# A change to a kernel

A Trainium2 kernel in raw Bass. Each change is traced through the code before it is run; then its result is given, and at the end why.

## The inputs

The reference program's inputs, by name, type and shape:

~~~text
x: float32 [32, 64, 1024]
itok_B_0_23: int32 [32]
itok_B_0_7: int32 [32]
L0_cond_W: float32 [1024, 1024]
L0_cond_b: float32 [1024]
L0_cond_lora_As: float32 [32, 1024, 16]
L0_cond_lora_Bs: float32 [32, 16, 1024]
L0_attn_wq: float32 [1024, 4096]
L0_attn_wk: float32 [1024, 1024]
L0_attn_wv: float32 [1024, 1024]
L0_attn_wo: float32 [4096, 1024]
L0_cond2_W: float32 [1024, 1024]
L0_cond2_Wr: float32 [8, 1024]
L0_cond2_A: float32 [8, 16, 1024]
L0_cond2_B: float32 [8, 1024, 16]
L0_ffn_base_w: float32 [1024, 1024]
L0_ffn_base_b: float32 [1024]
L0_ffn_A: float32 [64, 1024]
L0_ffn_B: float32 [16, 1024, 64]
L0_ffn_router_w: float32 [16, 1024]
~~~

## The kernel

This version passes the check below. Parts that the changes do not touch are left out, as marked.

~~~python
from contextlib import ExitStack
import numpy as np
import concourse.bass as bass
from concourse import mybir
F32 = mybir.dt.float32
F32R = mybir.dt.float32r
I32 = mybir.dt.int32
U32 = mybir.dt.uint32
ALU = mybir.AluOpType
ACT = mybir.ActivationFunctionType
AX = mybir.AxisListType
P = 128
D = 1024
KC = D // P
# ... lines 15 to 19 left out
TT = TOK // NT
# ... lines 21 to 56 left out
T_WO = len(W1_ORDER)
T_AR = T_WO + OKB * KC
# ... lines 59 to 91 left out
def build(nc, x, ids1, ids2, b1, A1, B1, wq, wk, wv, wo, W2, B2, Wf, bf, arf, wr2, tw, consts,
          gates_d, m_d, c2_d, o_d, ws_d, out):
    assert D == TOK and KC == TB
    with ExitStack() as ctx:
# ... lines 96 to 221 left out
        prod = sem("prod")
# ... lines 223 to 225 left out
        cb_sum = sem("cb_sum")
# ... lines 227 to 233 left out
        ws_out = sem("w_sums_out")
# ... lines 235 to 253 left out
        l_hi = sem("lora_hi")
        l_lo = sem("lora_lo")
# ... lines 256 to 260 left out
        c2_lo = sem("c2_lo")
        rexp = sem("route_exp")
        gates_in_sb = sem("gates_tok")
        hg_in = sem("hg_in")
        hf_in = sem("hf_in")
        g_prod = sem("g_prod")
        g_hi = sem("g_hi")
        g_split = sem("g_split")
        held = {e.engine: sem(f"held_{n}") for n, e in (("sp", nc.sync), ("pe", nc.tensor))}
        ident = CT[:, C_ID:C_ID + P]
        iota = CT[:, C_IOTA:C_IOTA + EF]
        block = ctx.enter_context(nc.Block())
        def view(t, n, lo=0, hi=None):
            v = t.rearrange("p (n m) -> p n m", n=n)
            return v[:, :, lo:hi] if hi is not None else v
        def hold(eng):
            eng.sem_inc(held[eng.engine], 1)
        def m_all_out(eng):
            for r in range(4):
                eng.wait_ge(m_out[r], 16 * (KC // 4 + (r == 0)))
        def chunk_of(tensors, k, t=None):
            a = (k % 4) * TOK + (0 if t is None else t * NT)
            return tensors[k // 4][:, a:a + (TOK if t is None else NT)]
        def o_lows(s, tensors=None):
            return (OLP if tensors is None else tensors)[2 * s:2 * s + 2]
        def tile_no(hf, i):
            return hf * T_N + i
        def pool_no(hf, i):
            return hf * T_POOL + i
        def dve_no(hf, i):
            return hf * T_DVE + i - T_POOL
        def raw_count(hf, i):
            loaded = [n for h in range(hf + 1) for n in range(i + 1 if h == hf else T_N)
                      if n != T_AR and n % 2 == i % 2]
            return 16 * len(loaded)
        def pair_no(hf, g, qd):
            return (hf * NKV + g) * QUADS + qd
        def q_done(n, i):
            return n * 7 + i + 1
        def quad_at(n, k):
            return n * 7 + k + 1
        def pair_count(n, h):
            gg, qd = divmod(n, QUADS)
            if h == 0 and gg >= NKV:
                return 16 * (4 * NKV + 3 * (gg - NKV) + 1 + qd)
            return 16 * (4 * gg + 2 + qd)
        def rotated_at(gg, qd, i):
            return 10 * gg + (0, 2, 6)[qd] + i + 1
        def qbase(hf):
            return hf * Q_N
# ... lines 311 to 319 stand in the diff
            return (i + 1) % 2
        def v_cols(t, m):
            return VX[t][:, m * 2 * P:(m + 1) * 2 * P].rearrange("p (s b k) -> p b s k", s=2, b=2)
        def o_lo_at(hf, kb, i):
            return (hf * OKB + kb) * 16 - 4 * (2 * hf + min(kb, 2)) + i + 1
        def o_parts(kb, m):
            if kb + 1 == OKB:
                return range(0)
            if kb == 0:
                return range((0, 4, 7, 10, 13)[m - 11], (4, 7, 10, 13, 16)[m - 11]) if m >= 11 else range(0)
            return range(2 * (m - 8), 2 * (m - 7)) if m >= 8 else range(0)
        def wo_q(kb, j, t):
            if kb == 0 and j < 2:
                return Q_WO + 2 * t + j
            return Q_WO + (kb * KC + j) * TT + t
        def wo_order(kb):
            jt = [(j, t) for j in range(KC) for t in range(TT)]
            return [(0, 0), (1, 0), (0, 1), (1, 1)] + jt[4:] if kb == 0 else jt
        @block.sync
        def _(sp):
            for t in range(TT):
                sp.sem_inc(out_done[t], 16)
            sp.dma_start(CT[:], consts).then_inc(ident_in, 16)
            sp.dma_start(ES[:], arf).then_inc(small_in, 16)
            def load_wf(t, k):
                a = k * D + t * NT
                sp.dma_start(X1[:, a:a + NT], Wf[:, a:a + NT]).then_inc(wf_in[t][k], 16)
            def load_w2(i):
                sp.dma_start(view(RAW[fold_buf(i)][:], KC),
                             W2.rearrange("(k p) n -> p k n", p=P)[:, :, i * P:(i + 1) * P]
                             ).then_inc(fold_in[fold_buf(i)], 16)
            load_w2(0)
            for k in range(KC):
                load_wf(0, k)
            load_w2(1)
            for k in range(KC):
                load_wf(1, k)
            sp.dma_start(view(AR32[:], KC, M_AF, M_AR), view(wr2, KC)).then_inc(const_in, 16)
            sp.dma_start(B1C[:], b1).then_inc(const_in, 16)
            sp.dma_start(BFC[:], bf).then_inc(const_in, 16)
            sp.dma_start(ID1[:], ids1.rearrange("(a b) -> a b", a=1)).then_inc(const_in, 16)
            for s in range(2):
                sp.dma_start(LID[s * SEQ:(s + 1) * SEQ, :],
                             ids2[s:s + 1, :].to_broadcast([SEQ, HALVES * TB])).then_inc(const_in, 16)
            def adapter(hf, n):
                return sp.value_load(ID1[0:1, hf * (BATCH // HALVES) + n:hf * (BATCH // HALVES) + n + 1],
                                     min_val=0, max_val=SLOTS - 1)
            def load_a1(hf, lo=0, hi=TT * SPT):
                for n in range(lo, hi):
                    t, n8 = n // SPT, n % SPT
# ... lines 370 to 376 left out
                                 ).then_inc(x_in[t][k], 16)
            def load_tile(hf, i, src):
                sp.dma_start(RAW[i % 2][:] if i < T_WO or i >= T_AR else view(RAW[i % 2][:], KC), src
                             ).then_inc(raw_in[i % 2], 16)
            for i in range(2, KC + 3):
                if i == 3:
                    load_x(0, 0)
                if 5 <= i <= KC:
                    sp.wait_ge(const_in, 16 * 6)
                    sp.wait_ge(fold_taken, 4)
                    load_a1(0, 4 * (i - 5), 4 * (i - 5) + 4)
                sp.wait_ge(fold_w, i - 1)
                sp.wait_ge(fold_prod, 3 * (i - 2) + 1)
                if i < KC:
                    load_w2(i)
                elif i == KC:
                    sp.dma_start(RAW[fold_buf(i)][:], B2).then_inc(fold_in[fold_buf(i)], 16)
                else:
                    load_tile(0, i - KC - 1, tw[TW_W + W1_ORDER[i - KC - 1][0]])
            def load_w1(hf, n):
                if n >= 2:
                    sp.wait_ge(w_lo, pool_no(hf, n - 2) + 1)
                elif hf:
                    sp.wait_ge(w_lo_d, dve_no(hf - 1, T_N - 2 + n) + 1)
                load_tile(hf, n, tw[TW_W + W1_ORDER[n][0]])
            def load_b1(hf, t, cols):
                for n8 in range(SPT):
                    m = adapter(hf, t * SPT + n8)
                    sp.dma_start(B1S[n8 * RANK1:(n8 + 1) * RANK1, cols], B1[bass.ds(m * RANK1, RANK1), cols]
                                 ).then_inc(b1_in, 16)
            def load_pair(n, hf, g, qd):
                dst = RAWP[:].rearrange("p (k m) -> p k m", k=KC)
                for h in range(2):
                    ks = slice(4 * h, 4 * h + 4)
                    if g == 0 and qd == 0:
                        sp.wait_ge(w_lo, pool_no(hf, T_WO - 2 + h) + 1)
                    elif h == 0 and hf == 0:
                        sp.wait_ge(s_sum, 4 * (n - 1) + 4)
                    elif h == 0:
                        sp.wait_ge(s_lo, 7 * (n - 1) + 1)
                    else:
                        sp.wait_ge(s_lo, 7 * (n - 1) + 6)
                    wide = 2 if hf == 0 or h == 1 else 1
                    if qd == QD_KV:
                        for s, w in enumerate((wk, wv)[:wide]):
                            sp.dma_start(dst[:, ks, s * P:(s + 1) * P],
                                         w.rearrange("(k p) n -> p k n", p=P)[:, ks, g * P:(g + 1) * P]
                                         ).then_inc(pair_in[h], 16)
                    else:
                        c = (g * GQ + 2 * (qd - 1)) * HD
# ... lines 427 to 433 stand in the diff
            def store_sums(n):
                sp.wait_ge(s_sum, 4 * n + 4)
                for k in range(4):
                    sp.dma_start(ws_d[n, k], WT[k][:]).then_inc(ws_out, 16)
            def load_sums(n, first):
                m = n - NKV * QUADS
                if first:
                    sp.wait_ge(ws_out, 64 * NKV * QUADS)
                for k, count in ((1, 3), (0, 4), (3, 5), (2, 7)):
                    if not first:
                        sp.wait_ge(s_lo, 7 * (n - 1) + count)
                    elif k == 1:
                        sp.wait_ge(cb_lo, C_N + C_AT["t1", 0])
                    elif k == 3:
                        sp.wait_ge(prod, qbase(1) + Q_WO)
                    sp.dma_start(WT[k][:], ws_d[m, k]).then_inc(ws_in[k], 16)
            def load_wo(hf, n):
                if n < 2:
                    sp.wait_ge(s_lo, 7 * (pair_no(hf, NKV - 1, QD_23)) + 7)
                else:
                    sp.wait_ge(w_lo, pool_no(hf, T_WO + n - 2) + 1)
                kb, j = n // KC, n % KC
                load_tile(hf, T_WO + n, wo.rearrange("(k p) n -> p k n", p=P)[:, kb * KC:(kb + 1) * KC,
                                                                              j * P:(j + 1) * P])
            def load_o(hf, kb):
                sp.wait_ge(o_stored, 16 * 4 * (hf * NKV + 2 * kb + 2))
                if kb == 0:
                    sp.wait_ge(qprod, q_done(pair_no(hf, NKV - 1, QD_23), 3))
                elif kb == 1:
                    sp.wait_ge(o_stored, 16 * 4 * (hf + 1) * NKV)
                    sp.wait_ge(qprod, q_done(pair_no(hf, NKV - 1, QD_23), 6))
                else:
                    sp.wait_ge(prod, qbase(hf) + wo_q(kb - 2, KC - 1, TT - 1) + 1)
                for c in range(KC):
                    sp.dma_start(chunk_of(o_lows(kb % 2, OWP), c), o_d[kb * KC + c]).then_inc(o_in[c], 16)
            def load_x1(hf):
                sp.wait_ge(qprod, q_done(pair_no(hf, NKV - 1, QD_23), 6))
                for j in range(KC):
                    sp.dma_start(X1[:, j * TOK:(j + 1) * TOK], x[hf * KC + j]).then_inc(x1_in[j], 16)
            for hf in range(HALVES):
                q_base = qbase(hf)
                sp.wait_ge(fold_prod, 3 * (KC + 1))
                if hf:
                    sp.wait_ge(prod, q_base)
                load_x(hf, 1)
                load_w1(hf, 2)
                for t in range(TT):
                    sp.wait_ge(out_done[t], hf * (16 * KC) + 16)
                load_b1(hf, 0, slice(0, D))
                for n in range(3, T_WO):
# ... lines 484 to 546 left out
        def _(pe):
# ... lines 548 to 552 left out
            def main(q, s, xh, xl, start=True, stop=True, m=P, chunk=lambda k: None):
                for k in range(KC):
                    chunk(k)
                    ws = slice(k * P, k * P + m)
                    mm = three(PJ[q % 4][0:m, :], WH[s][:, ws], WL[s][:, ws], xh(k), xl(k),
                               start and k == 0, stop and k == KC - 1)
                return mm
            def flat(tensor, t):
                return lambda k: tensor[:, k * TOK + t * NT:k * TOK + (t + 1) * NT]
            def parts(tensors, t):
                return lambda k: chunk_of(tensors, k, t)
            def tiled(tensor):
                return lambda k: tensor[:, k * NT:(k + 1) * NT]
            pe.wait_ge(small_in, 16)
            def fold_bank(q):
                if q >= 4:
                    pe.wait_ge(fold_taken, q - 3)
            for i in range(KC + 1):
                fold_bank(3 * i)
                pe.wait_ge(fold_in[fold_buf(i)], 16 * (i // 2 + 1))
                for k in range(KC):
                    mm = pe.matmul(PJ[3 * i % 4][:, 0:M_AF], RAW[fold_buf(i)][:, k * P:(k + 1) * P],
                                   ES[:, k * M_AF:(k + 1) * M_AF], start=(k == 0), stop=(k == KC - 1))
                mm.then_inc(fold_prod, 1)
                pe.wait_ge(fold_w, i + 1)
                hold(pe)
                for t in range(D // NT):
                    fold_bank(3 * i + 1 + t)
                    def chunk(k):
                        if i == 0:
                            pe.wait_ge(fold_split, t * KC + k + 1)
                    main(3 * i + 1 + t, fold_buf(i), flat(XH, t), parts(XLP, t), chunk=chunk).then_inc(fold_prod, 1)
            for hf in range(HALVES):
                q_base = qbase(hf)
                def tile_ready(i):
                    if i < T_POOL:
                        pe.wait_ge(w_lo, pool_no(hf, i) + 1)
                    else:
                        pe.wait_ge(w_lo_d, dve_no(hf, i) + 1)
                    hold(pe)
                def bank_free(q):
                    if q_base + q >= 4:
                        pe.wait_ge(taken, q_base + q + 1)
                def c_main(n, chunk=lambda k: None):
                    j, t = W1_ORDER[n]
                    q = QN[f"c{j}.{t}"]
                    tile_ready(T_W1 + n)
                    bank_free(q)
                    mm = main(q, n % 2, tiled(XTH[t]), tiled(XTL[t]), stop=False, chunk=chunk)
                    if n < 2:
# ... lines 603 to 609 stand in the diff
                def h_lora(t):
                    q = QN[f"h{t}"]
                    bank_free(q)
                    for k in range(KC):
                        ws = slice(t * D + k * P, t * D + (k + 1) * P)
                        mm = three(PJ[q % 4][:], AH[:, ws], AL[:, ws], tiled(XTH[t])(k), tiled(XTL[t])(k),
                                   k == 0, k == KC - 1)
                    mm.then_inc(prod, 1)
                pe.wait_ge(xt_lo, xt_no(hf, 0, KC - 1))
                pe.wait_ge(fold_taken, 3 * (KC + 1) - 1)
                hold(pe)
                c_main(0)
                pe.wait_ge(fold_taken, 3 * (KC + 1))
                c_main(1)
                pe.wait_ge(a_lo, hf + 1)
                hold(pe)
                h_lora(0)
                c_main(2)
                for n in range(3):
                    c_lora(n)
                for n in range(3, T_WO):
                    if n == 4:
                        pe.wait_ge(xt_lo, xt_no(hf, 1, KC - 1))
                        hold(pe)
                        h_lora(1)
                    c_main(n)
                    c_lora(n)
                def product(n, i, first):
                    name, bank = BLOCKS[i], (7 * n + i) % 4
                    gg, qd = divmod(n, QUADS)
                    pg, pq = divmod(n - 1, QUADS)
                    pe.wait_ge(s_lo, 7 * n + LOS[i])
                    if i < 4 and first:
                        pe.wait_ge(taken, q_base + Q_WO - 4 + i + 1 + 4)
                    elif i == 0:
                        pe.wait_ge(quad_in, quad_at(n - 1, A_U3))
                    elif i in (1, 2) and not first and pq == QD_KV:
                        pe.wait_ge(quad_in, quad_at(n - 1, (A_C22, A_C21)[i - 1]))
                    elif i in (1, 2, 3) and not first:
                        pe.wait_ge(rs_in, rotated_at(pg, pq, 1 if pq == QD_KV else i))
                    elif i == 4:
                        pe.wait_ge(p1_in, n + 1)
                    elif i == 5:
                        pe.wait_ge(rs_in, rotated_at(gg, qd, 0))
                    elif i == 6:
                        pe.wait_ge(quad_in, quad_at(n, A_U2))
                    hold(pe)
                    for k in range(4):
                        if first:
                            pe.wait_ge(cb_lo, hf * C_N + C_AT[name, k])
# ... lines 660 to 752 left out
                tile_ready(T_WO)
                tile_ready(T_WO + 1)
# ... lines 755 to 779 left out
                for kb in range(OKB):
                    s = kb % 2
                    for j in range(2 if kb == 0 else 0, KC):
                        tile_ready(T_WO + kb * KC + j)
# ... lines 784 to 887 left out
        def _(act):
# ... lines 889 to 917 left out
                    x_hi(0, 0, 2 * (i - 4) + 1)
                if i == KC:
                    act.wait_ge(fold_prod, 3 * KC)
                    tile_hi(0, 0)
                act.wait_ge(fold_taken, 3 * (i + 1))
                rows = MT[:, (i % 4) * D:(i % 4 + 1) * D]
                if i < KC:
                    act.dma_start(m_d.rearrange("o p (k n) -> k p o n", k=KC)[i], view(rows, KC)
                                  ).then_inc(m_out[i % 4], 16)
                else:
                    act.dma_start(c2_d, rows).then_inc(m_out[i % 4], 16)
            act.wait_ge(const_in, 16 * 6)
            act.wait_ge(fold_prod, 3 * (KC + 1))
            tile_hi(0, 1)
            for hf in range(HALVES):
                q_base = qbase(hf)
                def is_prod(q):
                    act.wait_ge(prod, q_base + q + 1)
                act.wait_ge(a_in, 16 * TT * SPT * (hf + 1))
                if hf:
                    act.wait_ge(prod, qbase(hf))
                act.copy(AH[:], AWS[hf][:]).then_inc(a_hi, 1)
                if hf == 0:
                    m_all_out(act)
                def c_hi(j):
                    is_prod(QN[f"c{j}.0"])
                    dst = CBH["b11" if j < 4 else "b21"][:, (j % 4) * NT:(j % 4 + 1) * NT]
                    act.activation(dst, PJ[QN[f"c{j}.0"] % 4][:], ACT.Identity, bias=B1C[:, j:j + 1]
                                   ).then_inc(cb_hi, 1)
                for n in range(2):
                    act.wait_ge(first_used, 2 * hf + n + 1)
                    tile_hi(hf, n + 2)
                    for k in range(4 * n, 4 * n + 4):
                        x_hi(hf, 1, k)
                def hm_high(t):
                    act.wait_ge(taken, q_base + QN[f"h{t}"] + 1 + 4)
                    if t:
                        act.wait_ge(prod, q_base + QN["c7.0"] + 1)
                    act.copy(HMH[:], HM[:, t * NT:(t + 1) * NT]).then_inc(l_hi, 1)
                def b1_high(n):
                    j, t = W1_ORDER[n]
                    act.wait_ge(b1_in, 16 * SPT * (3 * hf + 1 + (0 if t == 0 else 1 + (j >= 4))))
                    if n >= 3:
                        pj, pt = W1_ORDER[n - 3]
                        act.wait_ge(prod, q_base + QN[f"c{pj}.{pt}"] + 1)
                    elif hf:
                        act.wait_ge(gates_in_sb, 2 * hf)
                    act.copy(B1H[n % 3][:], B1S[:, j * P:(j + 1) * P]).then_inc(l_hi, 1)
                hm_high(0)
                b1_high(0)
# ... lines 968 to 980 stand in the diff
                    if i < 2:
                        act.wait_ge(pair_in[i], pair_count(n, i))
                    if g0:
                        act.wait_ge(prod, q_base + Q_WO - (1 if i < 2 else 0))
                        if i == 6:
                            act.wait_ge(cb_lo, hf * C_N + C_AT["t2", 3])
                    else:
                        act.wait_ge(qprod, q_done(n - 1, i))
                    src = {0: raw3[:, 0:4, 0:P], 1: raw3[:, 4:8, 0:P], 2: view(WT[1][:], 4), 4: view(WT[0][:], 4),
                           3: view(WT[3][:], 4), 5: raw3[:, 4:8, P:2 * P], 6: view(WT[2][:], 4)}[i]
                    sums = {2: 2, 4: 1, 3: 3 if g0 else 4, 6: 4 if g0 else 3}
                    if i in sums and hf == 0:
                        act.wait_ge(s_sum, 4 * n + sums[i])
                    elif i in sums:
                        k = {2: 1, 4: 0, 3: 3, 6: 2}[i]
                        act.wait_ge(ws_in[k], 16 * (n - NKV * QUADS + 1))
                    act.copy(view(SH[i][:], 4), src).then_inc(s_hi, 1)
                for j in range(4):
# ... lines 999 to 1005 stand in the diff
                    q = QN[f"c{j + 4}.1"]
                    is_prod(q)
                    xs = slice(j * NT, (j + 1) * NT)
                    act.activation(CBH["b22"][:, xs], PJ[q % 4][:], ACT.Identity, bias=B1C[:, j + 4:j + 5]
                                   ).then_inc(cb_hi, 1)
                    if j == 3:
                        s_high(pair_no(hf, 0, 0), 2)
# ... lines 1013 to 1019 stand in the diff
                def p1_copy(n):
                    act.wait_ge(qprod, q_done(n, PR_1))
                    if n:
                        act.wait_ge(quad_in, quad_at(n - 1, A_C12))
                    act.copy(X0[:], QB[(7 * n + PR_1) % 4][:]).then_inc(p1_in, 1)
                def exps(v):
                    act.wait_ge(nmax_in, v + 1)
                    for c in range(8):
                        r = (v % 2) * 8 + c
                        ss = SM[v % 2][:, c * SEQ:(c + 1) * SEQ]
                        ins = act.activation(ss, ss, ACT.Exp, bias=NMX[:, r:r + 1], scale=SM_SCALE,
                                             accum_out=SUM[:, r:r + 1])
                    ins.then_inc(exp_in, 1)
                def p_out(v):
                    gg, p, t = v // 4, v // 2 % 2, v % 2
                    act.wait_ge(p_turned, v + 1)
                    if gg:
                        act.wait_ge(pv_done, 4 * (gg - 1) + 2 * t + 2)
                    act.copy(view(PT[t][:], 2, p * 2 * P, (p + 1) * 2 * P), view(TBK, 2)).then_inc(pt_in, 1)
                def v_out(gg):
                    act.wait_ge(v_turned, gg + 1)
                    if gg:
                        act.wait_ge(pv_done, 4 * gg)
                    act.copy(VV[:], TP[0][:]).then_inc(v_in, 1)
                def o_out(gg, t, hb):
                    w = 4 * gg + 2 * t + hb
                    act.wait_ge(pv_done, w + 1)
                    if w:
                        act.wait_ge(o_stored, 16 * w)
                    for b in range(2):
                        ins = act.copy(view(OS_[:], GQ, b * P, (b + 1) * P), view(OB[b], GQ))
                    ins.then_inc(o_taken, 1)
                    act.wait_ge(o_taken, w + 1)
                    head = (gg % NKV) * GQ
                    c = t * NT + hb * (NT // 2)
                    act.dma_start(o_d.rearrange("h p n -> p h n")[:, head:head + GQ, c:c + NT // 2],
                                  view(OS_[:], GQ)).then_inc(o_stored, 16)
                last = pair_no(hf, NKV - 1, QD_23)
                last_gg = hf * NKV + NKV - 1
                def o_high(kb, i):
                    t, c = i // KC, i % KC
                    act.wait_ge(o_in[c], 16 * (hf * OKB + kb + 1))
                    if kb == 1:
                        act.wait_ge(pv_done, 4 * (last_gg + 1))
                    s = kb % 2
                    act.copy(OH[s][:, c * TOK + t * NT:c * TOK + (t + 1) * NT], chunk_of(o_lows(s, OWP), c, t)
                             ).then_inc(o_hi, 1)
                n0 = pair_no(hf, 0, 0)
                for i in (3, 5, 6):
                    s_high(n0, i)
                for g in range(NKV):
                    gg = hf * NKV + g
                    for qd in range(QUADS):
                        n = pair_no(hf, g, qd)
                        more = not (g == NKV - 1 and qd == QD_23)
                        for i in range(7):
# ... lines 1076 to 1110 left out
                            if not more:
                                if i == 2:
                                    act.wait_ge(qprod, q_done(last, 1))
                                    tile_hi(hf, T_WO)
                                if i == 3:
                                    act.wait_ge(qprod, q_done(last, 3))
                                    tile_hi(hf, T_WO + 1)
# ... lines 1118 to 1122 left out
                for kb in range(OKB):
                    for j in range(KC):
                        n = kb * KC + j
                        for t in range(TT):
# ... lines 1127 to 1147 left out
                            if t == TT - 1 and n + 2 < OKB * KC:
                                tile_hi(hf, T_WO + n + 2, wo_q(kb, j, t))
# ... lines 1150 to 1192 left out
                act.copy(H2H[:], H2[:]).then_inc(c2_hi, 1)
                c2_high(0)
                for s in range(KC):
                    if s < KC - 1:
                        tile_hi(hf, T_B + s + 1, Q_O - 1 if s == 0 else Q_O + TT * (s - 1) + 1)
                    if s < KC - 1:
                        c2_high(s + 1)
                    if s:
                        store(s - 1)
                    if hf + 1 < HALVES and s == KC - 1:
                        tile_hi(hf + 1, 0, Q_O + TT * (KC - 2) + 1 - Q_N)
                    if hf + 1 < HALVES and 3 <= s < 7:
                        x_hi(hf + 1, 0, 2 * (s - 3))
                        x_hi(hf + 1, 0, 2 * (s - 3) + 1)
                if hf + 1 < HALVES:
                    tile_hi(hf + 1, 1, Q_O + TT * (KC - 1) + 1 - Q_N)
                store(KC - 1)
        @block.gpsimd
        def _(pool):
            def tile_lo(hf, i):
                pool.wait_ge(w_hi, tile_no(hf, i) + 1)
                pool.tensor_tensor(WL[i % 2][:], RAW[i % 2][:], WH[i % 2][:].bitcast(F32), ALU.subtract
                                   ).then_inc(w_lo, 1)
            for hf in range(HALVES):
                q_base = qbase(hf)
                tile_lo(hf, 0)
                tile_lo(hf, 1)
                for n in range(2, T_WO):
                    tile_lo(hf, n)
                raw3 = RAWP[:].rearrange("p (k m) -> p k m", k=KC)
                a11, a12 = raw3[:, 0:4, 0:P], raw3[:, 4:8, 0:P]
                a21, a22 = raw3[:, 0:4, P:2 * P], raw3[:, 4:8, P:2 * P]
                s1, s2, s4, s3 = (view(WT[k][:], 4) for k in range(4))
                for n in range(pair_no(hf, 0, 0), pair_no(hf, 0, 0) + NKV * QUADS):
                    first = n == pair_no(hf, 0, 0)
                    def low(i, src, count):
                        pool.wait_ge(s_hi, 7 * n + count)
                        pool.tensor_tensor(view(SL[i][:], 4), src, view(SH[i][:].bitcast(F32), 4), ALU.subtract
                                           ).then_inc(s_lo, 1)
                    if hf:
                        low(0, a11, 1)
                        low(1, a12, 2)
                        low(2, s2, 3)
                        low(4, s1, 4)
                        low(3, s3, 5)
                        low(5, a22, 6)
                        low(6, s4, 7)
                        continue
                    if first:
# ... lines 1242 to 1263 stand in the diff
                        low(3, s3, 5)
                        pool.tensor_tensor(s4, a12, s2, ALU.subtract).then_inc(s_sum, 1)
                        low(5, a22, 6)
                        pool.wait_ge(s_sum, 4 * n + 4)
                        low(6, s4, 7)
                        continue
                    pool.tensor_tensor(s4, a12, s2, ALU.subtract).then_inc(s_sum, 1)
                    low(4, s1, 4)
                    pool.tensor_tensor(s3, a11, a21, ALU.subtract).then_inc(s_sum, 1)
                    pool.wait_ge(s_sum, 4 * n + 4)
                    low(3, s3, 5)
                    low(5, a22, 6)
                    low(6, s4, 7)
                def o_low(kb, i):
                    t, c = i // KC, i % KC
                    s = kb % 2
                    pool.wait_ge(o_hi, (hf * OKB + kb) * 16 + i + 1)
                    pool.tensor_tensor(chunk_of(o_lows(s), c, t), chunk_of(o_lows(s, OWP), c, t),
                                       OH[s][:, c * TOK + t * NT:c * TOK + (t + 1) * NT].bitcast(F32), ALU.subtract
                                       ).then_inc(o_lo, 1)
                tile_lo(hf, T_WO)
                tile_lo(hf, T_WO + 1)
                for i in range(KC + 4):
                    o_low(0, i)
                for kb in range(OKB):
                    for j in range(KC):
                        n = kb * KC + j
                        if n + 2 < OKB * KC:
                            tile_lo(hf, T_WO + n + 2)
                        for i in (*o_parts(kb, 2 * j), *o_parts(kb, 2 * j + 1)):
                            if kb or i < KC + 4:
                                o_low(kb + 1, i)
                pool.wait_ge(w_hi, tile_no(hf, T_AR) + 1)
                pool.tensor_tensor(view(WL[0][:], KC, 0, M_AR), view(AR32[:], KC),
                                   view(WH[0][:].bitcast(F32), KC, 0, M_AR), ALU.subtract).then_inc(w_lo, 1)
                pool.wait_ge(hf_in, hf + 1)
                for c in range(KC):
                    pool.wait_ge(comb_in[c // 2], hf * 64 + 64)
                    pool.tensor_tensor(chunk_of(GP, c), chunk_of(GP, c), HF[:], ALU.mult).then_inc(g_prod, 1)
        @block.vector
        def _(dve):
            dve.sem_inc(taken, 4)
            def wf_lo(t, k):
                dve.wait_ge(fold_hi, 2 + t * (KC + 1) + k)
                a = k * D + t * NT
                dve.tensor_tensor(chunk_of(XLP, k, t), X1[:, a:a + NT], XH[:, a:a + NT].bitcast(F32), ALU.subtract
                                  ).then_inc(fold_split, 1)
            def w2_lo(i):
                dve.wait_ge(fold_hi, (1, KC + 2)[i] if i < 2 else WF_N + 1 + i)
# ... lines 1313 to 1357 left out
                if i >= 5:
                    x_lo(0, 0, 2 * (i - 5))
                    x_lo(0, 0, 2 * (i - 5) + 1)
                for n in range(3):
                    take(i, n)
            for hf in range(HALVES):
                q_base = qbase(hf)
                s_base = hf * STEP_N + 3
                steps[0] = 0
                def is_prod(q):
                    dve.wait_ge(prod, q_base + (q + 1))
                dve.wait_ge(a_hi, hf + 1)
                dve.tensor_tensor(AL[:], AWS[hf][:], AH[:].bitcast(F32), ALU.subtract).then_inc(a_lo, 1)
                def h_mask(t):
                    q = QN[f"h{t}"]
                    dve.wait_ge(out_done[t], hf * (16 * KC) + 16)
                    is_prod(q)
                    dve.tensor_tensor(view(HM[:, t * NT:(t + 1) * NT], SPT), view(PJ[q % 4][:], SPT),
                                      CT[:, C_LORA:C_LORA + SPT].unsqueeze(2).to_broadcast([P, SPT, SEQ]),
                                      ALU.mult).then_inc(taken, 1)
                def c_raw(name, j, dst):
                    q = QN[name]
                    is_prod(q)
                    dve.tensor_scalar(dst, PJ[q % 4][:], B1C[:, j:j + 1], None, ALU.add).then_inc(taken, 1)
                    return q_base + q + 1 + 4
                def cb_low(name, k, src):
                    xs = slice(k * NT, (k + 1) * NT)
                    dve.wait_ge(cb_hi, hf * C_N + C_AT[name, k])
                    dve.tensor_tensor(CBL[name][:, xs], src, CBH[name][:, xs].bitcast(F32), ALU.subtract
                                      ).then_inc(cb_lo, 1)
                def hm_low(t):
                    dve.wait_ge(l_hi, masked_no(hf, t))
                    ts = slice(t * NT, (t + 1) * NT)
                    dve.tensor_tensor(HML[:, ts], HM[:, ts], HMH[:].bitcast(F32), ALU.subtract).then_inc(l_lo, 1)
                def b1_low(n):
                    js = slice(W1_ORDER[n][0] * P, (W1_ORDER[n][0] + 1) * P)
                    dve.wait_ge(l_hi, lora_no(hf, n))
                    dve.tensor_tensor(B1L[:, js], B1S[:, js], B1H[n % 3][:].bitcast(F32), ALU.subtract
                                      ).then_inc(l_lo, 1)
                h_mask(0)
                hm_low(0)
                b1_low(0)
                b1_low(1)
                b1_low(2)
                for k in range(KC):
                    x_lo(hf, 1, k)
                for j in range(KC):
                    if j == 4:
                        h_mask(1)
                    name = "b11" if j < 4 else "b21"
# ... lines 1408 to 1426 stand in the diff
                    cb_low("b22", j, CE[1][:])
                    dve.wait_ge(cb_sum, cs + 1)
                    dve.tensor_tensor(CE[1][:], CE[1][:], CR[j][:], ALU.subtract).then_inc(cb_sum, 1)
                    dve.wait_ge(cb_sum, cs + 3)
                    dve.tensor_tensor(CR[j + 4][:], CR[j + 4][:], CE[1][:], ALU.subtract).then_inc(cb_sum, 1)
                    cb_low("t1", j, CR[j][:])
                    cb_low("t3", j, CE[0][:])
                    cb_low("t2", j, CE[1][:])
                    dve.wait_ge(cb_sum, cs + 4)
                    cb_low("t4", j, CR[j + 4][:])
                hd2 = HD // 2
                cos = CT[:, C_COS:C_COS + SEQ].unsqueeze(1).to_broadcast([P, SPT, SEQ])
                def rotate(src, dst, turn):
                    if turn > 1:
                        dve.wait_ge(rotated, turn - 1)
                    s3 = view(src, SPT)
                    dve.tensor_tensor(view(dst, SPT), s3, cos, ALU.mult)
                    for a, b in ((0, hd2), (hd2, 0)):
                        sin = CT[b:b + hd2, C_SIN:C_SIN + SEQ].unsqueeze(1).to_broadcast([hd2, SPT, SEQ])
                        ins = dve.tensor_tensor(view(RS[a:a + hd2, :], SPT), s3[b:b + hd2], sin, ALU.mult)
                    ins.then_inc(rs_in, 1)
                    dve.wait_ge(rs_in, turn)
                    dve.tensor_tensor(dst, dst, RS[:], ALU.add).then_inc(rotated, 1)
                def head_slot(gg, qd, r, t):
                    if qd == QD_KV:
                        if gg:
                            dve.wait_ge(scores, 4 * (gg - 1) + 3 + t)
                        return K[:, t * NT:(t + 1) * NT]
                    unit = 4 * gg + (0 if qd == QD_23 else -2) + t + 1
                    if unit > 0:
                        dve.wait_ge(scores, unit)
                    return Q[r][t][:]
                def mask(v):
                    dve.wait_ge(scores, v + 1)
                    if v >= 2:
                        dve.wait_ge(p_turned, v - 1)
                    ms = slice((v % 2) * 8, (v % 2 + 1) * 8)
                    m = CT[:, C_MASK:C_MASK + SEQ].unsqueeze(1).to_broadcast([P, 8, SEQ])
                    dve.tensor_tensor(view(SM[v % 2][:], 8), view(SCB, 8), m, ALU.add).then_inc(s_masked, 1)
                    dve.wait_ge(s_masked, v + 1)
                    dve.tensor_reduce(MX[:, ms], view(SM[v % 2][:], 8), AX.X, ALU.max).then_inc(max_in, 1)
                    dve.wait_ge(max_in, v + 1)
                    dve.tensor_scalar(NMX[:, ms], MX[:, ms], -SM_SCALE, None, ALU.mult).then_inc(nmax_in, 1)
                def normalise(v):
                    ms = slice((v % 2) * 8, (v % 2 + 1) * 8)
                    dve.wait_ge(exp_in, v + 1)
                    dve.reciprocal(RCP[:, ms], SUM[:, ms]).then_inc(rcp_in, 1)
                    dve.wait_ge(rcp_in, v + 1)
                    dve.tensor_tensor(view(SM[v % 2][:], 8), view(SM[v % 2][:], 8),
                                      RCP[:, ms].unsqueeze(2).to_broadcast([P, 8, SEQ]), ALU.mult
# ... lines 1477 to 1770 left out
~~~

## The check

Each version is built for the chip and then run in the instruction-level simulator with its race detector on. The run must end, and the outputs must be finite and agree with the reference within bounds. A version can fail by a data race, a semaphore race, a deadlock, NaN or inf, wrong values, a read of memory that it has not written, or a refusal by the build. The simulator fills memory that was never written with NaN and refuses most reads of bytes that still belong to an earlier tile.

## Change 1, to the kernel above

~~~diff
--- before.py
+++ after.py
@@ -311,9 +311,9 @@
         def xt_no(hf, t, k):
             return (hf * TT + t) * KC + k + 1
         def lora_no(hf, n):
-            return hf * (T_WO + TT) + n + 2 + (n >= KC)
+            return hf * (T_WO + TT) + n + 2 + (n > KC)
         def masked_no(hf, t):
-            return hf * (T_WO + TT) + 1 + t * (KC + 1)
+            return hf * (T_WO + TT) + 1 + t * (KC + 2)
         def c2_no(hf, s):
             return hf * (KC + 1) + s + 2
         def fold_buf(i):
@@ -427,7 +427,7 @@
                         sp.dma_start(dst[:, ks, 0:wide * P],
                                      wq.rearrange("(k p) n -> p k n", p=P)[:, ks, c:c + wide * HD]
                                      ).then_inc(pair_in[h], 16)
-                    if h == 0 and n and hf == 0:
+                    if h == (1 if n == 1 else 0) and n and hf == 0:
                         store_sums(n - 1)
                 if hf:
                     load_sums(n, g == 0 and qd == 0)
@@ -603,7 +603,7 @@
                         mm.then_inc(first_used, 1)
                 def c_lora(n):
                     j, t = W1_ORDER[n]
-                    pe.wait_ge(l_lo, lora_no(hf, n))
+                    pe.wait_ge(l_lo, max(lora_no(hf, n), masked_no(hf, t)))
                     hold(pe)
                     three(PJ[QN[f"c{j}.{t}"] % 4][:], B1H[n % 3][:], B1L[:, j * P:(j + 1) * P], HMH[:],
                           HML[:, t * NT:(t + 1) * NT], False, True).then_inc(prod, 1)
@@ -968,13 +968,13 @@
                 b1_high(1)
                 b1_high(2)
                 for n in range(KC):
+                    if n == KC - 1:
+                        hm_high(1)
                     c_hi(n)
                     if n >= 2:
                         tile_hi(hf, n + 2, QN[f"c{n}.0"])
-                    if n + 3 < KC:
+                    if n + 3 <= KC:
                         b1_high(n + 3)
-                hm_high(1)
-                b1_high(KC)
                 raw3 = RAWP[:].rearrange("p (k m) -> p k m", k=KC)
                 def s_high(n, i):
                     g0 = n == pair_no(hf, 0, 0)
@@ -999,7 +999,10 @@
                     n = KC + 2 * j
                     if n + 2 < T_WO:
                         tile_hi(hf, n + 2, QN[f"c{j}.1"])
-                    b1_high(n + 1)
+                    if j == 0:
+                        b1_high(n + 1)
+                    if n + 2 < T_WO:
+                        b1_high(n + 2)
                     if j == 3:
                         s_high(pair_no(hf, 0, 0), 0)
                         s_high(pair_no(hf, 0, 0), 1)
@@ -1013,7 +1016,7 @@
                         s_high(pair_no(hf, 0, 0), 4)
                     if n + 3 < T_WO:
                         tile_hi(hf, n + 3, QN[f"c{j + 4}.1"])
-                        b1_high(n + 2)
+                        b1_high(n + 3)
                     for i, (name, src) in enumerate((("t1", CR[j]), ("t3", CE[0]), ("t2", CE[1]), ("t4", CR[j + 4]))):
                         act.wait_ge(cb_sum, hf * 16 + 4 * j + i + 1)
                         act.copy(CBH[name][:, xs], src[:]).then_inc(cb_hi, 1)
@@ -1242,22 +1245,24 @@
                         pool.wait_ge(cb_lo, hf * C_N + C_AT["t1", 0])
                     else:
                         pool.wait_ge(s_lo, 7 * n)
-                        pool.wait_ge(ws_out, 64 * n)
+                    early = first or n == 1
                     for h in range(2):
                         pool.wait_ge(pair_in[h], pair_count(n, h))
-                    if first:
-                        low(0, a11, 1)
-                        low(1, a12, 2)
+                        if early:
+                            low(h, (a11, a12)[h], h + 1)
+                    if not first:
+                        pool.wait_ge(ws_out, 64 * n)
                     pool.tensor_tensor(s1, a21, a22, ALU.add).then_inc(s_sum, 1)
                     pool.wait_ge(s_sum, 4 * n + 1)
                     pool.tensor_tensor(s2, s1, a11, ALU.subtract).then_inc(s_sum, 1)
-                    if not first:
+                    if not early:
                         low(0, a11, 1)
                         low(1, a12, 2)
                     pool.wait_ge(s_sum, 4 * n + 2)
                     low(2, s2, 3)
                     if first:
                         pool.wait_ge(prod, q_base + Q_WO)
+                        pool.wait_ge(cb_sum, hf * 16 + 16)
                         pool.tensor_tensor(s3, a11, a21, ALU.subtract).then_inc(s_sum, 1)
                         low(4, s1, 4)
                         pool.wait_ge(s_sum, 4 * n + 3)
@@ -1408,19 +1413,22 @@
                     dve.wait_ge(cb_hi, hf * C_N + C_AT[name, j % 4])
                     dve.wait_ge(taken, c_raw(f"c{j}.0", j, CR[j][:]))
                     cb_low(name, j % 4, CR[j][:])
-                    if j + 3 < KC:
+                    if j + 3 <= KC:
                         b1_low(j + 3)
-                hm_low(1)
-                b1_low(KC)
+                    if j == KC - 2:
+                        hm_low(1)
                 for j in range(4):
                     if j:
                         dve.wait_ge(cb_lo, hf * C_N + C_AT["t2", j - 1])
                     c_raw(f"c{j}.1", j, CE[0][:])
-                    b1_low(KC + 2 * j + 1)
+                    if j == 0:
+                        b1_low(KC + 1)
+                    if j < 3:
+                        b1_low(KC + 2 * j + 2)
                     dve.wait_ge(cb_hi, hf * C_N + C_AT["b22", j])
                     dve.wait_ge(taken, c_raw(f"c{j + 4}.1", j + 4, CE[1][:]))
                     if j < 3:
-                        b1_low(KC + 2 * j + 2)
+                        b1_low(KC + 2 * j + 3)
                     cs = hf * 16 + 4 * j
                     dve.tensor_tensor(CR[j][:], CE[0][:], CR[j][:], ALU.subtract).then_inc(cb_sum, 1)
                     dve.tensor_tensor(CE[0][:], CE[1][:], CE[0][:], ALU.subtract).then_inc(cb_sum, 1)
~~~

### Trace

1. Hunks in order.
- `lora_no`, `masked_no`: semaphore numbers on `l_hi`/`l_lo`.
- `load_pair`: for n = 1 `store_sums(0)` moves after the h = 1 load (`ws_out`, `WT`).
- `c_lora`: waits on the larger of two `l_lo` counts.
- ACT: `hm_high(1)` moves to before `c_hi(7)`; `b1_high(8)` moves to trip n = 5 (`HMH`, `B1H`, `l_hi`).
- ACT second loop: `b1_high` runs one product earlier.
- Pool: lows 0 and 1 of n = 0 and n = 1 move into the loop of the `pair_in` waits, each right after its own wait; the `ws_out` wait moves down; a `cb_sum` wait precedes s3.
- DVE: `b1_low` and `hm_low(1)` move to match (`B1L`, `HML`, `l_lo`).

2. Do the `l_hi` increments match the new numbers? ACT issues hm0 (1), then b1 0, 1, 2 (2 to 4). Trips n = 0..5 issue b1 3..8 (5 to 10), since `n + 3 <= KC` ends at n = 5. Trip 7 issues hm1 (11). At j = 0 come b1 9, 10, 11 (12 to 14); at j = 1, 12 and 13; at j = 2, 14 and 15 (18). At j = 3 both guards fail (16 < 16, 17 < 16). `lora_no(0,8)` = 10, `lora_no(0,9)` = 12, `lora_no(0,15)` = 18, `masked_no(0,1)` = 1 + 10 = 11. All agree, and 18 per half equals `T_WO + TT` with 16 W1 tiles.

3. Does DVE increment `l_lo` in that same order? hm0, b1 0..2 give 1 to 4; j = 0..5 give b1 3..8 (5 to 10); j = 6 has no b1 (9 > 8) and issues `hm_low(1)` = 11. Then j = 0 issues 9, 10, 11; j = 1 issues 12, 13; j = 2 issues 14, 15; j = 3 nothing. The sequences are identical.

4. Does `c_lora(8)`, the first of t = 1, see its low half? Its own count is only 10, while `HML` for t = 1 is count 11. The line `max(lora_no(hf, n), masked_no(hf, t))` gives 11. For t = 0, n = 7, it gives max(9, 1) = 9. For n = 9, max(12, 11) = 12.

5. Is `HMH` overwritten while t = 0 products still read it? `hm_high(1)` keeps `act.wait_ge(prod, q_base + QN["c7.0"] + 1)`, and the skill's PE page has matmuls completing in program order, so products c0.0 to c7.0 are finished. `hm_low(0)` read it before, through `l_lo`. The copy reads `HM` for t = 1, covered by the `taken` wait on h1.

6. Can this form a cycle? DVE at j = 6 stops for `l_hi` 11, hence for c7.0. From the PE order h0, c0, c1, c2, c3, h1, c4, ..., c7, the bank of c7 is freed by `h_mask(1)`, issued at j = 4. Its `c_lora(7)` needs `b1_low(7)`, also j = 4. W1 tile 7 is split by ACT trip 5 (`tile_hi(hf, n + 2, ...)`), Pool following. ACT trip 6, which DVE's j = 6 `cb_hi` wait needs, precedes `hm_high(1)`. PE then stops at `c_lora(8)` until 11, which DVE now reaches without needing any t = 1 product.

7. `B1H`/`B1L` reuse. `b1_high(8)` writes `B1H[2]`, last read by c5.0, and waits for that product through `W1_ORDER[n - 3]`. `b1_high(10)` writes `B1H[1]` after c7.0; `b1_high(12)` writes `B1H[0]` after c4.1. `b1_low(8)` writes the j = 0 columns of `B1L`, last read by c0.0, finished before c5.0. `b1_low(9)` writes the j = 4 columns after c6.0, and `b1_low(11)` the j = 5 columns after c0.1. Each DVE low waits for the matching `l_hi`, which carries these orders.

8. `b1_high(8)` also waits `b1_in` for the first t = 1 column load. Its read of `B1S` is therefore covered. The SP position of `load_b1(hf, 1, ...)` is in lines left out. By then ACT has split tiles up to 7, so SP can pass up to `load_w1(9)`, whose wait is `w_lo` of tile 7. A position after `load_w1(10)` would block; the printed lines do not show one. `b1_high(9)` stays after `tile_hi(10)`, as before.

9. Second loop for stalls: at j = 0 DVE takes c0.1, then needs b1 9 and b1 10. ACT reaches both after `tile_hi(10)`, which needs product c0.1 only; b1 10 needs c7.0, already done. Then c4.1 needs `l_lo` 12, given. `b1_high(11)` needs c0.1. At j = 1 `b1_high(12)` needs c4.1, which ACT has passed already; `b1_high(13)` needs c1.1. No wait points forward.

10. `store_sums(0)` now follows the h = 1 load, whose wait is `s_lo` 6. Pool reaches that in n = 0 with `low(5)`, which needs nothing from the store. `s_sum` is then 4, so the store reads finished sums. Does Pool overwrite `WT` too soon at n = 1? Its lows 0 and 1 write only `SL[0]`, `SL[1]`; `pool.wait_ge(ws_out, 64 * n)` still stands before `pool.tensor_tensor(s1, ...)`. The full 64 covers four stores of 16, the count at which the skill's DMA page says data has landed.

11. `SL[0]`, `SL[1]` at n = 1: `low(0)` waits `s_hi` 8, after ACT's `qprod` wait on product 0 of pair 0; `low(1)` waits 9, after product 1. So PE has read the old halves. RAWP is covered by `pair_in`: h = 0 count 48 at n = 1. Sum s1 now waits for ACT's `s_high(1, 1)`; `s_high(1, 2)`, which needs s2, has the later count 10 against 9, so ACT never waits for s2 before issuing the one that Pool needs. `low(2, s2, 3)` keeps its count.

12. Pair 0: `low(0)` needs `s_hi` 1, given by ACT at j = 3 after c14 (`Q_WO - 1`); it no longer needs the second half loaded. The pool order 0, 1, s1, s2, 2 is unchanged.

13. New `cb_sum` 16 before s3: is it reachable? Each j contributes four sums; j = 3 ends at 16, needing `b22` from ACT, issued before `s_high(..., 2)`. That and `s_high(..., 4)` need `s_sum` 2 and 1, both before the new wait. `s_high(n0, 3)`, needing s3, comes after ACT's loop. DVE's last sum needs no Pool result from behind the new wait. The wait is reached and only adds order.

14. Second half: lora numbers start at 18, `hf` pools take the `if hf` branch, and `load_sums` is untouched.

15. The riskiest new access is the PE read of `HML` t = 1 in `c_lora(8)`, closed by the `max(...)` wait; the remaining doubt is the unprinted place of the t = 1 `B1S` load. No fault follows from the printed lines, so the forecast is that the check passes.

Verdict before the run: it passes the check (chance of passing: 83 in 100).

### Result

The version passed the check.

## Why change 1 passed

A near version failed with a data race:

~~~text
RaceCondition: Single-core race (core 0)
READ(h_masked_hi_161) without proper synchronization with prior op WRITE(h_masked_hi_161) which is Activation instruction #78, but this READ is only synchronized with Activation instructions through #77.
Prior Instruction I-17577 : ACT TensorCopy wait:S[prod]>=10 out=[dt.float32r@h_masked_hi_161_set:[[512, 128], [1, 512]]] in=[dt.float32@h_masked_82_set+512:[[1024, 128], [1, 512]]]  update:S[lora_hi]++1
[cut]
~~~

From that version to this one:

~~~diff
--- before.py
+++ after.py
@@ -604,5 +604,5 @@
                 def c_lora(n):
                     j, t = W1_ORDER[n]
-                    pe.wait_ge(l_lo, lora_no(hf, n))
+                    pe.wait_ge(l_lo, max(lora_no(hf, n), masked_no(hf, t)))
                     hold(pe)
                     three(PJ[QN[f"c{j}.{t}"] % 4][:], B1H[n % 3][:], B1L[:, j * P:(j + 1) * P], HMH[:],
~~~

The riskiest place is the first product of t = 1, `c_lora(8)`. The change splits `B1H` for n = 8 early, at ACT trip n = 5, but leaves `hm_high(1)` until trip n = 7. On `l_lo` the order therefore becomes: `b1_low(8)` gives 10, `hm_low(1)` gives 11. `lora_no(0, 8)` is 8 + 2 + 0 = 10, so that count alone would release the PE before the t = 1 `HMH` and `HML` are written. The line `max(lora_no(hf, n), masked_no(hf, t))` raises the wait to 11.

The near version waited for 10 only. The message names the `h_masked_hi` write behind `wait:S[prod]>=10`, which is `hm_high(1)` after c7.0, the tenth product. It says the read was ordered only through ACT #77. The reader's instruction is cut, so it is likely the PE in `c_lora(8)`, and #77 is likely `tile_hi(8)`, which `tile_ready` covers.

In the kernel before the change, `hm_high(1)` preceded `b1_high(KC)`: masked 10, lora 11. The later count covered both. The deciding rule comes from the code: a wait on a count covers only the increments up to it. The message confirms it.

The overwrite side holds too: `hm_high(1)` keeps its wait on c7.0, and the skill's PE page has matmuls complete in program order.

On a chip. No chip run of this version is shown, and a pass in the simulator leaves that open.

The trace in hindsight. The forecast was right. Step 4 decided it: it set 10 against 11 for `c_lora(8)` and closed the gap with the `max(...)` line, which is exactly the line whose absence raced. Steps 2 and 3 supplied the matching increment orders.

Step 14 is false in "lora numbers start at 18": 18 is the offset; `masked_no(1, 0)` is 19 and `lora_no(1, 0)` is 20.

Step 8 rested on the left-out position of the t = 1 `B1S` load; the pass settles that it does not block. Step 7 took the contents of `W1_ORDER`, and step 11 the full order of the `s_high` calls, from left-out lines.

To carry over. When a change reorders increments on a semaphore shared by two kinds of operand, recount every consumer that relied on the later count covering the earlier one, and check that its wait reaches the highest count among its operands.
